# A change to a kernel

A Trainium2 kernel in raw Bass. Each change is traced through the code before it is run; then its result is given, and at the end why.

## The inputs

From the reference program:

~~~python
kernel_name = 'mk_adaln_d1_jaxref_r8_b32f40'
~~~

The reference program's inputs, by name, type and shape:

~~~text
L0_attn_u: float32 [4, 512, 128]
L0_attn_w_in: float32 [384, 128]
L0_attn_b_in: float32 [384]
L0_attn_conv_w: float32 [384, 3]
L0_attn_conv_b: float32 [384]
L0_attn_w1: float32 [64, 33]
L0_attn_b1: float32 [64]
L0_attn_w2: float32 [256, 64]
L0_attn_b2: float32 [256]
L0_attn_filt_bias: float32 [2, 128]
L0_attn_filt_decay: float32 [2, 128]
L0_attn_w_out: float32 [128, 128]
L0_attn_b_out: float32 [128]
L0_ffn_gate_weight: float32 [32, 128]
L0_ffn_e_score_correction_bias: float32 [32]
L0_ffn_experts_gate_up: float32 [32, 128, 128]
L0_ffn_experts_down: float32 [32, 128, 64]
L0_ffn_shared_gate_w: float32 [128, 128]
L0_ffn_shared_up_w: float32 [128, 128]
L0_ffn_shared_down_w: float32 [128, 128]
L0_c: float32 [4, 128]
L0_wmod: float32 [128, 768]
~~~

## The kernel

This version passes the check below. Parts that the changes do not touch are left out, as marked.

~~~python
from contextlib import ExitStack
import concourse.bass as bass
import numpy as np
from concourse import mybir
F32 = mybir.dt.float32
F32R = mybir.dt.float32r
U32 = mybir.dt.uint32
I32 = mybir.dt.int32
ALU = mybir.AluOpType
ACT = mybir.ActivationFunctionType
AX_X = mybir.AxisListType.X
P = 128
B, L, D = 4, 512, 128
NJ = L // P
NT = B * NJ
NK = NJ // 2
LH = L // 2
HB = B // 2
HW = HB * D
STEPS = 4
SLOTS = 3
ORDER = 2
GROUPS = ORDER + 1
EMB, HID = 33, 64
E, TOP_K, N_GROUP, TOPK_GROUP = 32, 6, 8, 4
GS = E // N_GROUP
ROUTED_SCALE = 2.5
INTER = 64
PAIRS = E // 2
NU = PAIRS + 1
EPS = 1e-5
MAX8 = 8
BIG = 3.0e38
FREQ = 10.0
ROUND = 1.5 * 2.0 ** 23
ROOT_BITS = float(0x5F3759DF)
TWO_PI = (6.28125, 1.9340515136718750e-03, 1.2556659146298881e-06)
PI = 3.1415925
USLOTS = 3
HSLOTS = 5
WSLOTS = 4
LAG = 3
SCALE_AT = (0, 1)
NORMED_AT = ((0, 2), (0, 4))
TURNED_AT = ((0, 6), (0, 9))
SCALED_AT = ((0, 6), (0, 9))
LOGITS_AT = ((0, 8), (0, 11))
LOGITS_COPIED_AT = ((0, 8), (0, 11))
ROUTE_AT = ((0, 6), (1, 1), (1, 8))
WEIGHTS_TURNED_AT = ((0, 13), (1, 7), (1, 14))
WEIGHTS_COPIED_AT = ((0, 13), (1, 7), (1, 14))
LATE_CHUNKS_AT = ((0, 1), (0, 2), (0, 4))
EARLY_CHUNKS = 2
CHUNK = 2
def build(nc, io, out):
    ctx = ExitStack()
    with ctx:
        def sem(name):
            return ctx.enter_context(nc.semaphore(name))
        def sb(name, shape, dt=F32):
            return ctx.enter_context(nc.sbuf_tensor(name, shape, dt))
        def overlay(region, *groups):
            got, most = {}, 0
            for group in groups:
                with ExitStack() as inner:
                    words = 0
                    for name, shape, dt in group:
                        got[name] = inner.enter_context(nc.sbuf_tensor(name, shape, dt))
                        words += int(np.prod(shape[1:]))
                    most = max(most, words)
            sb(region, [P, most + 16])
            return got
        GATE_BANKS, UP_BANKS = (0, 1, 4), (2, 3, 5)
        FILTER_ODD, FILTER_EVEN = (7, 3), (6, 2)
        STEP_ODD, STEP_EVEN = (4, 2), (5, 3)
        bank = [ctx.enter_context(nc.psum_tensor(f"bank{i}", [P, 512], F32)) for i in range(8)]
        x = sb("x", [P, B, NJ, D])
        fwd_hi = sb("fwd_hi", [P, 2, NK, 2, LH], F32R)
        fwd_lo = sb("fwd_lo", [P, 2, NK, 2, LH], F32R)
        inv_hi = sb("inv_hi", [P, 2, NK, 2, LH], F32R)
        inv_lo = sb("inv_lo", [P, 2, NK, 2, LH], F32R)
        weights = overlay(
            "region_weights",
            [("w_hi", [P, NU, 3, D], F32R), ("w_lo", [P, NU, 3, D], F32R)],
            [("not_used", [P, 2 * NU * 3 * D - B * L], F32), ("h_t", [P, B, L], F32)],
        )
        w_hi, w_lo, h_t = (weights[k] for k in ("w_hi", "w_lo", "h_t"))
        v = sb("v", [P, B, L])
        tok_hi = sb("tok_hi", [P, NJ, B, D], F32R)
        tok_lo = sb("tok_lo", [P, NJ, B, D], F32R)
        w_stage = sb("w_stage", [P, 2, CHUNK, 3, D])
        ident = sb("ident", [P, P])
        w_in_t = sb("w_in_t", [P, GROUPS * D])
        w_out_t = sb("w_out_t", [P, D])
        w_out_g = sb("w_out_g", [P, B, D])
        gate_w_t = sb("gate_w_t", [P, E])
        cols = sb("cols", [P, 15])
        tap_bias = sb("tap_bias", [P, 3, GROUPS])
        conv_bias = sb("conv_bias", [P, 3, GROUPS])
# ... lines 100 to 111 left out
        big = overlay(
            "region_spectra",
            [("decay", [P, NJ, ORDER * D], F32),
             ("wmod", [P, 6 * D], F32)],
            [("y_hi", [P, SLOTS, 2, 2 * HW], F32R), ("y_lo", [P, SLOTS, 2, 2 * HW], F32R), ("gap", [P, 16], F32),
# ... lines 117 to 120 left out
        mid = overlay(
            "region_gates",
            [("gates", [P, ORDER, B, L], F32)],
            [("xhat", [P, NT, D], F32), ("comb_t", [E, NT * P], F32)],
        )
# ... lines 126 to 136 left out
        filt = overlay(
            "region_filter",
            [("pos_t", [EMB + 1, L], F32), ("w1a", [EMB + 1, HID], F32), ("w2a", [HID + 1, ORDER * D], F32),
             ("wave", [HID + 1, L], F32)],
            [("filt_c", [P, ORDER, NJ, D], F32), ("filt_s", [P, ORDER, NJ, D], F32)],
            [("pair_weights", [P, WSLOTS, L], F32)],
        )
        filt_c, filt_s, pair_weights = filt["filt_c"], filt["filt_s"], filt["pair_weights"]
        decay, wmod, y_hi, y_lo, odd, folded = (
            big[k] for k in ( "decay", "wmod", "y_hi", "y_lo", "odd", "folded"))
        silu_g, act, act_hi, act_lo = (big[k] for k in ("silu_g", "act", "act_hi", "act_lo"))
        moe_t = big["moe_t"]
        silu_rep, ga, ga_sign, turns, angle = (
            small[k] for k in ("silu_rep", "ga", "ga_sign", "turns", "angle"))
        y, cross, even_odd = small["y"], small["cross"], small["even_odd"]
        scores, biased, group_max, group_left, group_in = (
            small[k] for k in ("scores", "biased", "group_max", "group_left", "group_in"))
        masked, left, top8, weight_sum, comb = (small[k] for k in ("masked", "left", "top8", "weight_sum", "comb"))
        pos_t, w1a, w2a, wave = (filt[k] for k in ("pos_t", "w1a", "w2a", "wave"))
        h_hi = tok_hi[:].rearrange("p j b d -> p (j b d)")[:, 0:NJ * ORDER * D].rearrange("p (j c) -> p j c", j=NJ)
        h_lo = tok_lo[:].rearrange("p j b d -> p (j b d)")[:, 0:NJ * ORDER * D].rearrange("p (j c) -> p j c", j=NJ)
        h_time = decay
        x_tiles = x[:].rearrange("p b j d -> p (b j) d")
        h2 = v
        h2_hi = tok_hi[:].rearrange("p j b d -> p (j b d)").rearrange("p (b l) -> p b l", b=B)
        h2_lo = tok_lo[:].rearrange("p j b d -> p (j b d)").rearrange("p (b l) -> p b l", b=B)
        SA, CA, GA, SB, CB, GB = range(6)
        DECAY, FBIAS, BOUT, CORR = slice(0, 256), slice(256, 512), slice(512, 640), slice(640, 672)
        mod_in, filt_in, const_in, proj_in, late_in = (
            sem(n) for n in ("mod_in", "filt_in", "const_in", "proj_in", "late_in"))
        pair_in = [sem(f"pair_in{i}") for i in range(WSLOTS)]
        x_in = [sem(f"x_in{b}") for b in range(B)]
        c_in, dft_in, inv_in, conv_bias_done = sem("c_in"), sem("dft_in"), sem("inv_in"), sem("conv_bias_done")
        n_chunks = -(-NU // CHUNK)
        w_in_sem = [sem(f"w_in{i}") for i in range(2)]
        silu_c_done, rep_done, mod_mm, ga_mm, ga_copied, mod_done, ga_done, zero_done = (
            sem(n) for n in ("silu_c_done", "rep_done", "mod_mm", "ga_mm", "ga_copied", "mod_done", "ga_done", "zero_done"))
        rstd_done, xhat_done, xhat_t, h_t_done = (
            sem(n) for n in ("rstd_done", "xhat_done", "xhat_t", "h_t_done"))
        proj_mm, mid_done, gates_done, v_done = (
            sem(n) for n in ("proj_mm", "mid_done", "gates_done", "v_done"))
        z_mm, angle_in, angle_done, wave_done, decay_done, h_mm, h_done, h_hi_done, h_lo_done, filt_done = (
            sem(n) for n in ("z_mm", "angle_in", "angle_done", "wave_done", "decay_done", "h_mm", "h_done",
                             "h_hi_done", "h_lo_done", "filt_done"))
        w_hi_done, w_lo_done = sem("w_hi_done"), sem("w_lo_done")
        v_t, tok_hi_done, tok_lo_done, odd_mm, even_mm, odd_copied, folded_done, prod_done = (
            sem(n) for n in ("v_t", "tok_hi_done", "tok_lo_done", "odd_mm", "even_mm", "odd_copied", "folded_done",
                             "prod_done"))
# ... lines 185 to 196 left out
        def chunk_units(q):
            return q * CHUNK, min(NU, (q + 1) * CHUNK)
        def unit(b, u):
            return NU * b + u + 1
        def before(u):
            return u - USLOTS if u >= USLOTS else max(r for r in range(NU) if r % USLOTS == u % USLOTS) - NU
        def half_slot(u):
            return HSLOTS - 1 if u == PAIRS else u % (HSLOTS - 1)
        def half_before(u):
            return max(r for r in range(-NU, u) if half_slot(r % NU) == half_slot(u))
        def conv_place(m):
            return (GROUPS - 1, m) if m < B else ((m - B) // B, m % B)
        def conv_out(m):
            return v[:, m] if m < B else gates[:, (m - B) // B, m % B]
        def conv_bank(m):
            return bank[2 + m if m < B else 6 + m % 2]
        def step_projections(s):
            return (B + 2 * s, B + 2 * s + 1)
        def step_batches(s):
            return range(HB * (s % 2), HB * (s % 2) + HB)
        def slot(s, kt):
            return (NK * s + kt) % SLOTS
        def slot_reader(s, kt):
            q = NK * s + kt - SLOTS
            return q // NK if q >= 0 else None
        @block.sync
        def _(sp):
            def load_x(b):
                sp.dma_start(x[:, b], io["x"][b].rearrange("(j p) d -> p j d", p=P)).then_inc(x_in[b], 16)
# ... lines 226 to 241 left out
            def load_weights(q):
                a, z = chunk_units(q)
                if q >= 2:
                    sp.wait_ge(w_lo_done, q - 1)
                sp.dma_start(w_stage[:, q % 2, 0:z - a], io["w_experts"][:, a:z]).then_inc(w_in_sem[q % 2], 16)
            for q in range(n_chunks - 1):
                load_weights(q)
            sp.wait_ge(prod_done, NK * STEPS)
            def store(b):
                sp.wait_ge(out_done, b)
                sp.dma_start(out[bass.ds(b - 1, 1)].rearrange("o (j p) d -> p (o j) d", p=P),
                             x[:, bass.ds(b - 1, 1)].rearrange("p o j d -> p (o j) d")).then_inc(stored, 16)
            def spread_weights(b, first):
                for u in range(PAIRS):
                    if not first or u >= WSLOTS:
                        sp.wait_ge(act_done, unit(b, u - WSLOTS if u >= WSLOTS else u - WSLOTS + PAIRS - NU))
                    for i in range(2):
                        e = 2 * u + i
# ... lines 260 to 276 left out
        def _(pool):
            chain = [0]
            def link(ins):
                chain[0] += 1
                ins.then_inc(pool_chain, 1)
                pool.wait_ge(pool_chain, chain[0])
# ... lines 283 to 295 left out
            link(te.tensor_tensor(ga[:], ga[:], ga_sign[:], ALU.mult))
            pool.wait_ge(proj_in, 64)
            link(te.tensor_tensor(w_out_g[:], ga[:], w_out_t[:].unsqueeze(1).to_broadcast([P, B, D]), ALU.mult))
            pool.wait_ge(const_in, 32)
            link(te.tensor_tensor(ga[:], ga[:], rows[:, BOUT].unsqueeze(1).to_broadcast([P, B, D]), ALU.mult))
            for b in range(B):
                pool.wait_ge(xhat_done, b + 1)
                te.tensor_tensor(x[:, b], x[:, b], ga[:, b].unsqueeze(1).to_broadcast([P, NJ, D]),
                                 ALU.add).then_inc(ga_done, 1)
            def split_weights(q):
                a, z = chunk_units(q)
                pool.wait_ge(w_hi_done, q + 1)
                if z * 3 * D > NU * 3 * D - B * L:
                    pool.wait_ge(proj_mm, GROUPS * B)
                te.tensor_tensor(w_lo[:, a:z], w_stage[:, q % 2, 0:z - a], w_hi[:, a:z].bitcast(F32),
                                 ALU.subtract).then_inc(w_lo_done, 1)
            def split_h2(b):
                pool.wait_ge(h2_hi_done, b + 1)
                te.tensor_tensor(h2_lo[:, b], h2[:, b], h2_hi[:, b].bitcast(F32),
                                 ALU.subtract).then_inc(h2_lo_done, 1)
            for q in range(EARLY_CHUNKS):
                split_weights(q)
            for s in range(STEPS):
                for kt in range(NK):
                    q = NK * s + kt
# ... lines 321 to 323 left out
                    te.tensor_tensor(even_odd[:, 0], y[:, kt, 0], y[:, kt, 1], ALU.add).then_inc(even_odd_done, 1)
                    te.tensor_tensor(even_odd[:, 1], y[:, kt, 0], y[:, kt, 1], ALU.subtract).then_inc(even_odd_done, 1)
                    for par in range(2):
                        pool.wait_ge(even_odd_done, 2 * q + par + 1)
                        pool.wait_ge(y_hi_done, 2 * q + par + 1)
                        te.tensor_tensor(y_lo[:, slot(s, kt), par], even_odd[:, par],
                                         y_hi[:, slot(s, kt), par].bitcast(F32), ALU.subtract).then_inc(y_lo_done, 1)
                if 1 <= s < STEPS - 1:
                    split_weights(EARLY_CHUNKS + s - 1)
            pool.wait_ge(y_lo_done, 2 * NK * STEPS)
            link(te.memset(group_max[:], BIG))
            link(te.memset(masked[:, :, 0:E], 0.0))
# ... lines 336 to 340 left out
            def experts(b):
                for u in range(NU):
                    pool.wait_ge(act_hi_done, unit(b, u))
                    nc.gpsimd.tensor_tensor(act_lo[:, half_slot(u)], act[:, u % USLOTS], act_hi[:, half_slot(u)].bitcast(F32),
                                            ALU.subtract).then_inc(act_lo_done, 1)
                    if isinstance(b, int) and (b, u) in LATE_CHUNKS_AT:
                        split_weights(n_chunks - len(LATE_CHUNKS_AT) + LATE_CHUNKS_AT.index((b, u)))
                    if isinstance(b, int) and (b, u) in SCALED_AT:
                        split_h2(HB + SCALED_AT.index((b, u)))
# ... lines 350 to 353 left out
        def _(act_e):
            sc = nc.scalar
            act_e.wait_ge(c_in, 16)
            sc.activation(silu_c[:], c_t[:], ACT.Silu).then_inc(silu_c_done, 1)
            act_e.wait_ge(z_mm, 1)
            sc.activation(angle[:], bank[6][0:HID, :], ACT.Copy, scale=FREQ).then_inc(angle_in, 1)
            act_e.wait_ge(ga_mm, 1)
            sc.activation(ga[:].rearrange("p b d -> p (b d)"), bank[7][:], ACT.Copy).then_inc(ga_copied, 1)
            act_e.wait_ge(const_in, 32)
            sc.activation(rows[:, DECAY], rows[:, DECAY], ACT.Exp).then_inc(act_chain, 1)
            act_e.wait_ge(act_chain, 1)
            for j in range(NJ):
                sc.activation(decay[:, j], rows[:, DECAY], ACT.Exp, scale=consts[:, j:j + 1]).then_inc(decay_done, 1)
            act_e.wait_ge(mod_done, 1)
            for b in range(B):
                act_e.wait_ge(xhat_t, b + 1)
                sc.activation(h_t[:, b], bank[b % 2][:], ACT.Identity, bias=modT[:, SA, b:b + 1],
                              scale=modT[:, CA, b:b + 1]).then_inc(h_t_done, 1)
            act_e.wait_ge(angle_done, 1)
            sc.activation(wave[0:HID], angle[:], ACT.Sin).then_inc(wave_done, 1)
            act_e.wait_ge(conv_bias_done, 1)
            def project(m):
                g, _ = conv_place(m)
                act_e.wait_ge(proj_mm, m + 1)
                for i, cut in enumerate((slice(0, 1), slice(1, L - 1), slice(L - 1, L))):
                    last = sc.activation(conv_out(m)[:, cut], conv_bank(m)[:, cut], ACT.Identity,
                                         bias=conv_bias[:, i, g:g + 1], scale=cols[:, 6 + g:7 + g])
                last.then_inc(mid_done, 1)
            for m in range(B):
                project(m)
            act_e.wait_ge(h_done, 1)
            sc.activation(h_hi, h_time[:], ACT.Copy).then_inc(h_hi_done, 1)
            def split_weights(q):
                a, z = chunk_units(q)
                act_e.wait_ge(w_in_sem[q % 2], 16 * (q // 2 + 1))
                sc.activation(w_hi[:, a:z], w_stage[:, q % 2, 0:z - a], ACT.Copy).then_inc(w_hi_done, 1)
            def copy_odd(q, bank_odd):
                act_e.wait_ge(odd_mm, q + 1)
                if q:
                    act_e.wait_ge(folded_done, 2 * q)
                sc.activation(odd[:], bank_odd[:], ACT.Copy).then_inc(odd_copied, 1)
            def split_tokens(s, b):
                act_e.wait_ge(v_t, HB * s + b % HB + 1)
                sc.activation(tok_hi[:, :, b], bank[b % 2][:].rearrange("p (j d) -> p j d", j=NJ),
                              ACT.Copy).then_inc(tok_hi_done, 1)
            copy_odd(0, bank[FILTER_ODD[0]])
            for b in range(HB):
                split_tokens(0, b)
            copy_odd(1, bank[FILTER_ODD[1]])
            for q in range(EARLY_CHUNKS):
                split_weights(q)
            def split_spectra(q):
                s, kt = divmod(q, NK)
                if slot_reader(s, kt) is not None:
                    act_e.wait_ge(inv_mm, HB * (slot_reader(s, kt) + 1))
                for par in range(2):
                    act_e.wait_ge(even_odd_done, 2 * q + par + 1)
                    sc.activation(y_hi[:, slot(s, kt), par], even_odd[:, par], ACT.Copy).then_inc(y_hi_done, 1)
            for s in range(STEPS):
                if s >= 2:
                    for b in step_batches(s):
                        split_tokens(s, b)
                    for m in step_projections(s):
                        project(m)
                if s:
                    split_spectra(NK * s - 1)
                copy_odd(NK + NK * s, bank[STEP_ODD[0]])
                if s < 2:
                    for m in step_projections(s):
                        project(m)
                if s == 0:
                    for b in step_batches(1):
                        split_tokens(1, b)
                copy_odd(NK + NK * s + 1, bank[STEP_ODD[1]])
                split_spectra(NK * s)
                if s < STEPS - 1:
                    split_weights(2 + s)
            split_spectra(NK * STEPS - 1)
            for q in range(STEPS + 1, n_chunks - len(LATE_CHUNKS_AT)):
                split_weights(q)
            def normalise(b):
                act_e.wait_ge(rstd_done, b + 1)
                for t in range(b * NJ, (b + 1) * NJ):
                    last = sc.activation(xhat[:, t], x_tiles[:, t], ACT.Identity, bias=bias_col[:, t:t + 1],
                                         scale=rstd[:, t:t + 1])
                last.then_inc(xhat_done, 1)
            def scale_by_channel(b):
                act_e.wait_ge(xhat_t, B + b + 1)
                sc.activation(h2[:, b], bank[b if b < HB else 7][:], ACT.Identity, bias=modT[:, SB, b:b + 1],
                              scale=modT[:, CB, b:b + 1]).then_inc(h2_done, 1)
                act_e.wait_ge(h2_done, b + 1)
                sc.activation(h2_hi[:, b], h2[:, b], ACT.Copy).then_inc(h2_hi_done, 1)
            def batch_scores(b):
                return scores[:, b * NJ:(b + 1) * NJ].rearrange("p t e -> p (t e)")
            def logits_out(b):
                act_e.wait_ge(logits_mm, b + 1)
                if b < HB:
                    sc.activation(batch_scores(b), bank[4][:, b * NJ * E:(b + 1) * NJ * E],
                                  ACT.Sigmoid).then_inc(scores_done, 1)
                else:
                    sc.activation(batch_scores(b), bank[7][:, 0:NJ * E], ACT.Copy).then_inc(logits_copied, 1)
                if b == B - 1:
                    act_e.wait_ge(logits_copied, B - HB)
                    late = scores[:, HB * NJ:NT].rearrange("p t e -> p (t e)")
                    sc.activation(late, late, ACT.Sigmoid).then_inc(scores_done, 2)
            def weights_by_expert(b):
                act_e.wait_ge(comb_tr, b + 1)
                sc.activation(comb_t[:, b * L:(b + 1) * L], bank[7 if b else 5][0:E, :],
                              ACT.Copy).then_inc(comb_t_done, 1)
            act_e.wait_ge(y_lo_done, 2 * NK * STEPS)
            normalise(0)
            scale_by_channel(0)
# ... lines 466 to 470 left out
            def high(b, d):
                act_e.wait_ge(act_done, unit(b, d))
                u = d % NU
                last_user = half_before(u) + d - u
                if not isinstance(b, int) or NU * b + last_user >= 0:
                    act_e.wait_ge(down_mm, unit(b, last_user))
                sc.activation(act_hi[:, half_slot(u)], act[:, u % USLOTS], ACT.Copy).then_inc(act_hi_done, 1)
            def moe_sum(b):
                act_e.wait_ge(down_mm, unit(b, -1))
                sc.activation(moe_t[:], bank[6][:], ACT.Copy, scale=modT[:, GB, bass.ds(b - 1, 1)]).then_inc(moe_done, 1)
            def experts(b, first):
                for u in range(NU):
                    if u == LAG and not first:
                        moe_sum(b)
                    act_e.wait_ge(gate_mm, unit(b, u))
                    sc.activation(silu_g[:, u % USLOTS], bank[GATE_BANKS[u % USLOTS]][:], ACT.Silu).then_inc(silu_done, 1)
                    if u >= 1 or not first:
                        high(b, u - 1)
# ... lines 489 to 506 left out
        def _(dve):
            ve = nc.vector
            chain = [0]
            def link(ins):
                chain[0] += 1
                ins.then_inc(dve_chain, 1)
                dve.wait_ge(dve_chain, chain[0])
            def tile_stats(b):
                for t in range(b * NJ, (b + 1) * NJ):
                    last = ve.bn_stats(stats[:, t], x_tiles[:, t])
                link(last)
                for t in range(b * NJ, (b + 1) * NJ):
                    last = ve.bn_aggr(mv[:, t], stats[:, t])
                link(last)
            def norm_scale(at):
                link(ve.tensor_scalar(var_eps[:, at], mv[:, at, 1], EPS, None, ALU.add))
                link(ve.tensor_scalar(rstd[:, at].bitcast(I32), var_eps[:, at].bitcast(I32), -0.5, ROOT_BITS,
                                      ALU.mult, ALU.add))
                for step in range(3):
                    link(ve.tensor_tensor(newton[:, at], rstd[:, at], rstd[:, at], ALU.mult))
                    link(ve.scalar_tensor_tensor(newton[:, at], newton[:, at], -0.5, var_eps[:, at], ALU.mult, ALU.mult))
                    last = ve.scalar_tensor_tensor(rstd[:, at], newton[:, at], 1.5, rstd[:, at], ALU.add, ALU.mult)
                    if step < 2:
                        link(last)
                return last
# ... lines 532 to 548 left out
            for b in range(B):
                for t in range(b * NJ, (b + 1) * NJ):
                    last = ve.tensor_scalar(xhat[:, t], x_tiles[:, t], mv[:, t, 0:1], rstd[:, t:t + 1],
                                            ALU.subtract, ALU.mult)
                last.then_inc(xhat_done, 1)
            dve.wait_ge(angle_in, 1)
# ... lines 555 to 562 left out
            link(ve.tensor_tensor(conv_bias[:, 1], tap_bias[:, 1], cols[:, 12:15], ALU.add))
            ve.tensor_tensor(conv_bias[:, 0], conv_bias[:, 1], tap_bias[:, 2], ALU.add)
            link(ve.tensor_tensor(conv_bias[:, 2], conv_bias[:, 1], tap_bias[:, 0], ALU.add))
            ve.tensor_tensor(conv_bias[:, 1], conv_bias[:, 2], tap_bias[:, 2], ALU.add).then_inc(conv_bias_done, 1)
            for j in range(NJ):
                dve.wait_ge(h_mm, j // 2 + 1)
                dve.wait_ge(decay_done, j + 1)
                link(ve.tensor_tensor(h_time[:, j], bank[6 + j // 2][:, (j % 2) * 256:(j % 2 + 1) * 256], decay[:, j],
                                      ALU.mult))
                last = ve.tensor_tensor(h_time[:, j], h_time[:, j], rows[:, FBIAS], ALU.add)
            last.then_inc(h_done, 1)
            dve.wait_ge(h_hi_done, 1)
            ve.tensor_tensor(h_lo, h_time[:], h_hi.bitcast(F32), ALU.subtract).then_inc(h_lo_done, 1)
            def outer_taps(m):
                g, _ = conv_place(m)
                dst, src = conv_out(m), conv_bank(m)
                dve.wait_ge(mid_done, m + 1)
                link(ve.scalar_tensor_tensor(dst[:, 1:L], src[:, 0:L - 1], cols[:, 3 + g:4 + g], dst[:, 1:L],
                                             ALU.mult, ALU.add))
                ve.scalar_tensor_tensor(dst[:, 0:L - 1], src[:, 1:L], cols[:, 9 + g:10 + g], dst[:, 0:L - 1],
                                        ALU.mult, ALU.add).then_inc(v_done if m < B else gates_done, 1)
            def fold(q, bank_even):
                dve.wait_ge(even_mm, q + 1)
                dve.wait_ge(odd_copied, q + 1)
                ve.tensor_tensor(folded[:, 0], bank_even[:], odd[:], ALU.add).then_inc(folded_done, 1)
                ve.tensor_tensor(folded[:, 1], bank_even[:], odd[:], ALU.subtract).then_inc(folded_done, 1)
                dve.wait_ge(folded_done, 2 * q + 2)
            def rotate(kt):
                two = lambda a: a.rearrange("p (n d) -> p n d", n=ORDER)
                for side in range(2):
                    hc, hs = (two(folded[:, side, i * HW:(i + 1) * HW]) for i in ((0, 1), (1, 0))[side])
                    i = 2 * kt + side
                    cos, sin, neg = (consts[:, 4 * a + i:4 * a + i + 1] for a in (1, 2, 3))
                    ve.tensor_scalar(filt_c[:, :, i], hc, cos, None, ALU.mult)
                    link(ve.tensor_scalar(filt_s[:, :, i], hs, cos, None, ALU.mult))
                    ve.scalar_tensor_tensor(filt_c[:, :, i], hs, sin, filt_c[:, :, i], ALU.mult, ALU.add)
                    ve.scalar_tensor_tensor(filt_s[:, :, i], hc, neg, filt_s[:, :, i], ALU.mult,
                                            ALU.add).then_inc(filt_done, 1)
            def split_tokens(s, b):
                dve.wait_ge(tok_hi_done, HB * s + b % HB + 1)
                ve.tensor_tensor(tok_lo[:, :, b], bank[b % 2][:].rearrange("p (j d) -> p j d", j=NJ),
                                 tok_hi[:, :, b].bitcast(F32), ALU.subtract).then_inc(tok_lo_done, 1)
            def multiply_spectra(s, kt):
                n, q = s // 2, NK * s + kt
                shape = [P, 2, 2 * HB, D]
                tiles = lambda a: a.rearrange("p i (r d) -> p i r d", d=D)
                f = lambda a: a[:, n, 2 * kt:2 * kt + 2].unsqueeze(2).to_broadcast(shape)
                if s:
                    dve.wait_ge(even_odd_done, 2 * (q - NK) + 2)
                ve.tensor_tensor(tiles(y[:, kt]), tiles(folded[:]), f(filt_c), ALU.mult)
                ve.tensor_tensor(tiles(cross[:]), tiles(folded[:]), f(filt_s), ALU.mult).then_inc(prod_done, 1)
            def add_products(s, kt):
                dve.wait_ge(prod_done, NK * s + kt + 1)
                for side in range(2):
                    for i in range(2):
                        dst = y[:, kt, side, i * HW:(i + 1) * HW]
                        last = ve.tensor_tensor(dst, dst, cross[:, side, (1 - i) * HW:(2 - i) * HW],
                                                ALU.subtract if i == side else ALU.add)
                last.then_inc(y_done, 1)
            def gate(s, b):
                by_parity = lambda a: a.rearrange("p (m par) -> p par m", par=2)
                dve.wait_ge(inv_mm, HB * s + b % HB + 1)
                ve.tensor_tensor(by_parity(v[:, b]), bank[6 + b % 2][:].rearrange("p (par m) -> p par m", par=2),
                                 by_parity(gates[:, s // 2, b]), ALU.mult).then_inc(v_done, 1)
            def residual(b):
                dve.wait_ge(attn_mm, b + 1)
                dve.wait_ge(ga_done, b + 1)
                ve.tensor_tensor(x[:, b].rearrange("p j d -> p (j d)"), bank[2 + b % 2][:],
                                 x[:, b].rearrange("p j d -> p (j d)"), ALU.add).then_inc(x1_done, 1)
            def second_norm(b, count):
                at = slice(b * NJ, (b + count) * NJ)
                link(norm_scale(at))
                ve.scalar_tensor_tensor(bias_col[:, at], mv[:, at, 0], -1.0, rstd[:, at],
                                        ALU.mult, ALU.mult).then_inc(rstd_done, count)
# ... lines 637 to 650 left out
            def route_experts(b):
                at = slice(b * NJ, (b + 1) * NJ)
                for s in range(GS):
                    last = ve.copy_predicated(masked[:, at, s:E:GS], group_in[:, at].bitcast(U32), biased[:, at, s:E:GS])
                link(last)
                for t in range(b * NJ, (b + 1) * NJ):
                    last = ve.max(top8[:, t], masked[:, t])
                link(last)
                for t in range(b * NJ, (b + 1) * NJ):
                    last = ve.match_replace(left[:, t], top8[:, t], masked[:, t], -BIG)
                link(last)
            def route_weights(b):
                at = slice(b * NJ, (b + 1) * NJ)
                link(ve.scalar_tensor_tensor(scores[:, at], left[:, at, 0:E], -BIG, scores[:, at], ALU.is_equal, ALU.mult))
                link(ve.tensor_reduce(weight_sum[:, at], scores[:, at], AX_X, ALU.add))
                link(ve.tensor_scalar(weight_sum[:, at], weight_sum[:, at], 1e-20, None, ALU.add))
                link(ve.reciprocal(weight_sum[:, at], weight_sum[:, at]))
                ve.scalar_tensor_tensor(comb[:, at], scores[:, at], ROUTED_SCALE,
                                        weight_sum[:, at].unsqueeze(2).to_broadcast([P, NJ, E]), ALU.mult,
                                        ALU.mult).then_inc(comb_done, 1)
            for m in range(B):
                outer_taps(m)
            for b in range(HB):
                split_tokens(0, b)
            for kt in range(NK):
                if kt:
# ... lines 677 to 681 left out
            for s in range(STEPS):
                for kt in range(NK):
                    if NK * s + kt:
                        dve.wait_ge(y_done, NK * s + kt)
                    fold(NK + NK * s + kt, bank[STEP_EVEN[kt]])
                    if s and kt == NK - 1:
                        for b in step_batches(s - 1):
                            gate(s - 1, b)
                    multiply_spectra(s, kt)
                    if s + kt == 0 or (1 <= s < STEPS - 1 and kt == NK - 1):
                        for b in step_batches(s + 1):
                            split_tokens(s + 1, b)
                    add_products(s, kt)
                    if s + kt == 0:
                        for m in step_projections(0):
                            outer_taps(m)
                if s < STEPS - 1:
                    for m in step_projections(s + 1):
                        outer_taps(m)
            for b in range(HB):
                residual(b)
                dve.wait_ge(x1_done, b + 1)
                tile_stats(b)
                second_norm(b, 1)
            gate(STEPS - 1, HB)
            dve.wait_ge(tables_done, 1)
            route_groups(0)
            route_experts(0)
            route_weights(0)
            gate(STEPS - 1, B - 1)
            for b in range(HB, B):
                residual(b)
# ... lines 714 to 716 left out
            def output(b):
                dve.wait_ge(moe_tr, b)
                done = x[:, bass.ds(b - 1, 1)].rearrange("p o j d -> p (o j d)")
                ve.tensor_tensor(done, bank[7][:], done, ALU.add).then_inc(out_done, 1)
            def experts(b, first):
                for u in range(NU):
                    dve.wait_ge(silu_done, unit(b, u))
                    dve.wait_ge(up_mm, unit(b, u))
                    if not first or u >= USLOTS:
                        dve.wait_ge(act_lo_done, unit(b, before(u)))
                    if u < PAIRS:
# ... lines 728 to 731 left out
                        ve.tensor_tensor(act[:, u % USLOTS], pair_weights[:, u % WSLOTS], act[:, u % USLOTS],
                                         ALU.mult).then_inc(act_done, 1)
                    else:
                        ve.tensor_tensor(act[:, u % USLOTS], bank[UP_BANKS[u % USLOTS]][:], silu_g[:, u % USLOTS],
                                         ALU.mult).then_inc(act_done, 1)
# ... lines 737 to 751 left out
        def _(pe):
            te = nc.tensor
            def three(dst, stat, mov, start, stop):
                (sh, sl), (mh, ml) = stat, mov
                te.matmul(dst, sl, mh, start=start, stop=False)
                te.matmul(dst, sh, ml, start=False, stop=False)
                return te.matmul(dst, sh, mh, start=False, stop=stop)
            def halves(hi, lo, *at):
                return hi[at], lo[at]
            pe.wait_ge(mod_in, 16)
            pe.wait_ge(silu_c_done, 1)
# ... lines 763 to 774 left out
            def turn_norm(b, norm):
                late = norm and b >= HB
                pe.wait_ge(xhat_done, norm * B + b + 1)
                if not norm and b >= 2:
                    pe.wait_ge(h_t_done, b - 1)
                if late and b > HB:
                    pe.wait_ge(logits_copied, b - HB)
                for j in range(NJ):
                    last = te.transpose(bank[7 if late else b % 2][:, j * P:(j + 1) * P], xhat[:, b * NJ + j], ident[:])
                last.then_inc(xhat_t, 1)
            def project(m):
                g, b = conv_place(m)
                if m < B:
                    pe.wait_ge(h_t_done, b + 1)
                elif m == B:
                    pe.wait_ge(folded_done, 2)
                elif m == B + 2:
                    pe.wait_ge(gates_done, 2)
                te.matmul(conv_bank(m)[:], w_in_t[:, g * D:(g + 1) * D], h_t[:, b], start=True,
                          stop=True).then_inc(proj_mm, 1)
            def forward(even, odd_bank, kt, moving):
                for par, dst, done in ((1, odd_bank, odd_mm), (0, even, even_mm)):
                    for part in range(2):
                        for j in range(NK):
                            last = three(dst[:, part * HW:(part + 1) * HW],
                                         halves(fwd_hi, fwd_lo, slice(None), par, j, part, slice(kt * P, (kt + 1) * P)),
                                         moving(par * NK + j), j == 0, j == NK - 1)
                    last.then_inc(done, 1)
            for b in range(B):
                turn_norm(b, 0)
            for m in range(2):
                project(m)
            pe.wait_ge(wave_done, 1)
            pe.wait_ge(zero_done, 1)
            pe.wait_ge(ga_copied, 1)
            for j in range(NJ):
                last = te.matmul(bank[6 + j // 2][:, (j % 2) * 256:(j % 2 + 1) * 256], wave[:, j * P:(j + 1) * P], w2a[:],
                                 start=True, stop=True)
                if j % 2:
                    last.then_inc(h_mm, 1)
            for m in range(2, B):
                project(m)
            pe.wait_ge(h_lo_done, 1)
            pe.wait_ge(dft_in, 32)
            for kt in range(NK):
                if kt:
                    pe.wait_ge(v_done, 2)
                forward(bank[FILTER_EVEN[kt]], bank[FILTER_ODD[kt]], kt, lambda t: (h_hi[:, t], h_lo[:, t]))
            def to_tokens(s):
                for b in step_batches(s):
                    pe.wait_ge(v_done, HB * s + b % HB + 1)
                    if s:
                        pe.wait_ge(tok_lo_done, HB * s + b % HB - 1)
                    for j in range(NJ):
                        par, jj = divmod(j, NK)
                        last = te.transpose(bank[b % 2][:, j * P:(j + 1) * P],
                                            v[:, b, 2 * P * jj + par:2 * P * (jj + 1):2], ident[:])
                    last.then_inc(v_t, 1)
            def step_forward(s):
                b = step_batches(s)[0]
                pe.wait_ge(tok_lo_done, HB * (s + 1))
                for kt in range(NK):
                    if s:
                        pe.wait_ge(folded_done, 2 * (NK * s + kt) + 2)
                    elif kt:
                        pe.wait_ge(folded_done, 2 * NK)
                    else:
                        pe.wait_ge(v_done, B)
                    forward(bank[STEP_EVEN[kt]], bank[STEP_ODD[kt]], kt, lambda t: (tok_hi[:, t, b:b + HB], tok_lo[:, t, b:b + HB]))
            def back(s, b):
                i = b % HB
                if s < STEPS - 1:
                    pe.wait_ge(gates_done, 2 * (s + 1) + i + 1)
                if s:
                    pe.wait_ge(v_done, B + HB * (s - 1) + i + 1)
                for par in range(2):
                    for kt in range(NK):
                        pe.wait_ge(y_lo_done, 2 * (NK * s + kt) + par + 1)
                        for part in range(2):
                            at = slice(part * HW + i * D, part * HW + (i + 1) * D)
                            last = three(bank[6 + i][:, par * LH:(par + 1) * LH],
                                         halves(y_hi, y_lo, slice(None), slot(s, kt), par, at),
                                         halves(inv_hi, inv_lo, slice(None), par, kt, part),
                                         kt + part == 0, kt + part == NK)
                    if par == 0 and (s, b) == (STEPS - 1, HB):
                        turn_norm(0, 1)
                last.then_inc(inv_mm, 1)
            def attention_out(b):
                pe.wait_ge(v_done, (ORDER * B) + b + 1)
                pe.wait_ge(ga_done, b + 1)
                if b >= 2:
                    pe.wait_ge(x1_done, b - 1)
                for j in range(NJ):
                    last = te.matmul(bank[2 + b % 2][:, j * D:(j + 1) * D], v[:, b, j * P:(j + 1) * P], w_out_g[:, b],
                                     start=True, stop=True)
                last.then_inc(attn_mm, 1)
            def logits(b):
                pe.wait_ge(h2_done, b + 1)
                if b == 1:
                    pe.wait_ge(scores_done, b)
                for j in range(NJ):
                    dst = bank[4][:, (b * NJ + j) * E:(b * NJ + j + 1) * E] if b < HB else bank[7][:, j * E:(j + 1) * E]
                    last = te.matmul(dst, h2[:, b, j * P:(j + 1) * P], gate_w_t[:], start=True, stop=True)
                last.then_inc(logits_mm, 1)
            def weights_by_expert(b):
                pe.wait_ge(comb_done, b + 1)
                if b == 1:
                    pe.wait_ge(logits_copied, B - HB)
                if b >= 2:
                    pe.wait_ge(comb_t_done, b)
                    pe.wait_ge(out_done, 1)
                for j in range(NJ):
                    last = te.transpose(bank[7 if b else 5][0:E, j * P:(j + 1) * P], comb[:, b * NJ + j], ident[:])
                last.then_inc(comb_tr, 1)
            for s in range(STEPS):
                to_tokens(s)
                if s >= 2:
                    for m in step_projections(s):
                        project(m)
                step_forward(s)
                if s < 2:
                    for m in step_projections(s):
                        project(m)
                if s == 1:
                    pe.wait_ge(inv_in, 32)
                if s:
                    for b in step_batches(s - 1):
                        back(s - 1, b)
            for b in range(HB):
                attention_out(b)
            back(STEPS - 1, HB)
            pe.wait_ge(late_in, 16)
            logits(0)
            back(STEPS - 1, HB + 1)
            turn_norm(1, 1)
            attention_out(HB)
# ... lines 911 to 914 left out
            def down(b, d):
                u = d % NU
                if u == 0 and (not isinstance(b, int) or b > 0):
                    pe.wait_ge(moe_done, b)
                pe.wait_ge(act_lo_done, unit(b, d))
                three(bank[6][:], halves(w_hi, w_lo, slice(None), u, 2), (act_hi[:, half_slot(u)], act_lo[:, half_slot(u)]),
                      u == 0, u == NU - 1).then_inc(down_mm, 1)
            def turn_sum(b):
                pe.wait_ge(moe_done, b)
                if isinstance(b, int) and b == 1:
                    pe.wait_ge(comb_t_done, 2)
                for j in range(NJ):
                    last = te.transpose(bank[7][:, j * P:(j + 1) * P], moe_t[:, j * P:(j + 1) * P], ident[:])
                last.then_inc(moe_tr, 1)
            def experts(b, first):
                tokens = (h2_hi[:, bass.ds(b, 1)].rearrange("p o l -> p (o l)"),
                          h2_lo[:, bass.ds(b, 1)].rearrange("p o l -> p (o l)"))
                for u in range(NU):
                    if not first or u >= USLOTS:
                        pe.wait_ge(act_done, unit(b, before(u)))
# ... lines 935 to 937 left out
                    if first:
                        pe.wait_ge(w_lo_done, u // CHUNK + 1)
                    three(bank[GATE_BANKS[u % USLOTS]][:], halves(w_hi, w_lo, slice(None), u, 0), tokens, True, True).then_inc(gate_mm, 1)
                    if first and u < B - HB:
                        pe.wait_ge(x1_done, HB + u + 1)
                    three(bank[UP_BANKS[u % USLOTS]][:], halves(w_hi, w_lo, slice(None), u, 1), tokens, True, True).then_inc(up_mm, 1)
                    if not first or u >= LAG:
                        down(b, u - LAG)
# ... lines 946 to 965 left out
def kernel(**inputs):
# ... lines 967 to 1006 left out
    for name, a in arrays.items():
        feed[f"in_{name}"] = _np.ascontiguousarray(a)
        args[name] = nc.dram_tensor(f"in_{name}", a.shape, _mybir.dt.from_np(a.dtype), kind="ExternalInput").ap()
    out = nc.dram_tensor("out_0", (B, L, D), _mybir.dt.float32, kind="ExternalOutput").ap()
# ... lines 1011 to 1014 left out
~~~

## The check

Each version is built for the chip and then run in the instruction-level simulator with its race detector on. The run must end, and the outputs must be finite and agree with the reference within bounds. A version can fail by a data race, a semaphore race, a deadlock, NaN or inf, wrong values, a read of memory that it has not written, or a refusal by the build. The simulator fills memory that was never written with NaN and refuses most reads of bytes that still belong to an earlier tile.

## Change 1, to the kernel above

~~~diff
--- before.py
+++ after.py
@@ -79,12 +79,14 @@
         fwd_lo = sb("fwd_lo", [P, 2, NK, 2, LH], F32R)
         inv_hi = sb("inv_hi", [P, 2, NK, 2, LH], F32R)
         inv_lo = sb("inv_lo", [P, 2, NK, 2, LH], F32R)
+        SETUP_WORDS = 2 * NJ * ORDER * D + B * L
         weights = overlay(
             "region_weights",
             [("w_hi", [P, NU, 3, D], F32R), ("w_lo", [P, NU, 3, D], F32R)],
-            [("not_used", [P, 2 * NU * 3 * D - B * L], F32), ("h_t", [P, B, L], F32)],
+            [("not_used", [P, 2 * NU * 3 * D - SETUP_WORDS], F32), ("h_hi", [P, NJ, ORDER * D], F32R),
+             ("h_lo", [P, NJ, ORDER * D], F32R), ("h_t", [P, B, L], F32)],
         )
-        w_hi, w_lo, h_t = (weights[k] for k in ("w_hi", "w_lo", "h_t"))
+        w_hi, w_lo, h_hi, h_lo, h_t = (weights[k] for k in ("w_hi", "w_lo", "h_hi", "h_lo", "h_t"))
         v = sb("v", [P, B, L])
         tok_hi = sb("tok_hi", [P, NJ, B, D], F32R)
         tok_lo = sb("tok_lo", [P, NJ, B, D], F32R)
@@ -153,8 +155,6 @@
             small[k] for k in ("scores", "biased", "group_max", "group_left", "group_in"))
         masked, left, top8, weight_sum, comb = (small[k] for k in ("masked", "left", "top8", "weight_sum", "comb"))
         pos_t, w1a, w2a, wave = (filt[k] for k in ("pos_t", "w1a", "w2a", "wave"))
-        h_hi = tok_hi[:].rearrange("p j b d -> p (j b d)")[:, 0:NJ * ORDER * D].rearrange("p (j c) -> p j c", j=NJ)
-        h_lo = tok_lo[:].rearrange("p j b d -> p (j b d)")[:, 0:NJ * ORDER * D].rearrange("p (j c) -> p j c", j=NJ)
         h_time = decay
         x_tiles = x[:].rearrange("p b j d -> p (b j) d")
         h2 = v
@@ -209,7 +209,7 @@
         def conv_out(m):
             return v[:, m] if m < B else gates[:, (m - B) // B, m % B]
         def conv_bank(m):
-            return bank[2 + m if m < B else 6 + m % 2]
+            return bank[2 + m if m < B else m % 2 if m in step_projections(1) else 6 + m % 2]
         def step_projections(s):
             return (B + 2 * s, B + 2 * s + 1)
         def step_batches(s):
@@ -305,7 +305,7 @@
             def split_weights(q):
                 a, z = chunk_units(q)
                 pool.wait_ge(w_hi_done, q + 1)
-                if z * 3 * D > NU * 3 * D - B * L:
+                if z * 3 * D > NU * 3 * D - SETUP_WORDS:
                     pool.wait_ge(proj_mm, GROUPS * B)
                 te.tensor_tensor(w_lo[:, a:z], w_stage[:, q % 2, 0:z - a], w_hi[:, a:z].bitcast(F32),
                                  ALU.subtract).then_inc(w_lo_done, 1)
@@ -379,10 +379,11 @@
                     last = sc.activation(conv_out(m)[:, cut], conv_bank(m)[:, cut], ACT.Identity,
                                          bias=conv_bias[:, i, g:g + 1], scale=cols[:, 6 + g:7 + g])
                 last.then_inc(mid_done, 1)
-            for m in range(B):
+            for m in range(B - 1):
                 project(m)
             act_e.wait_ge(h_done, 1)
-            sc.activation(h_hi, h_time[:], ACT.Copy).then_inc(h_hi_done, 1)
+            sc.activation(h_hi[:], h_time[:], ACT.Copy).then_inc(h_hi_done, 1)
+            project(B - 1)
             def split_weights(q):
                 a, z = chunk_units(q)
                 act_e.wait_ge(w_in_sem[q % 2], 16 * (q // 2 + 1))
@@ -415,15 +416,18 @@
                         split_tokens(s, b)
                     for m in step_projections(s):
                         project(m)
+                if s == 1:
+                    copy_odd(NK + NK * s, bank[STEP_ODD[0]])
                 if s:
                     split_spectra(NK * s - 1)
-                copy_odd(NK + NK * s, bank[STEP_ODD[0]])
+                if s != 1:
+                    copy_odd(NK + NK * s, bank[STEP_ODD[0]])
+                if s == 0:
+                    for b in step_batches(1):
+                        split_tokens(1, b)
                 if s < 2:
                     for m in step_projections(s):
                         project(m)
-                if s == 0:
-                    for b in step_batches(1):
-                        split_tokens(1, b)
                 copy_odd(NK + NK * s + 1, bank[STEP_ODD[1]])
                 split_spectra(NK * s)
                 if s < STEPS - 1:
@@ -572,7 +576,7 @@
                 last = ve.tensor_tensor(h_time[:, j], h_time[:, j], rows[:, FBIAS], ALU.add)
             last.then_inc(h_done, 1)
             dve.wait_ge(h_hi_done, 1)
-            ve.tensor_tensor(h_lo, h_time[:], h_hi.bitcast(F32), ALU.subtract).then_inc(h_lo_done, 1)
+            ve.tensor_tensor(h_lo[:], h_time[:], h_hi[:].bitcast(F32), ALU.subtract).then_inc(h_lo_done, 1)
             def outer_taps(m):
                 g, _ = conv_place(m)
                 dst, src = conv_out(m), conv_bank(m)
@@ -692,10 +696,10 @@
                         for b in step_batches(s + 1):
                             split_tokens(s + 1, b)
                     add_products(s, kt)
-                    if s + kt == 0:
-                        for m in step_projections(0):
+                    if (s, kt) in ((0, 1), (1, 0)):
+                        for m in step_projections(s):
                             outer_taps(m)
-                if s < STEPS - 1:
+                if 1 <= s < STEPS - 1:
                     for m in step_projections(s + 1):
                         outer_taps(m)
             for b in range(HB):
@@ -788,8 +792,6 @@
                     pe.wait_ge(h_t_done, b + 1)
                 elif m == B:
                     pe.wait_ge(folded_done, 2)
-                elif m == B + 2:
-                    pe.wait_ge(gates_done, 2)
                 te.matmul(conv_bank(m)[:], w_in_t[:, g * D:(g + 1) * D], h_t[:, b], start=True,
                           stop=True).then_inc(proj_mm, 1)
             def forward(even, odd_bank, kt, moving):
@@ -816,15 +818,15 @@
                 project(m)
             pe.wait_ge(h_lo_done, 1)
             pe.wait_ge(dft_in, 32)
-            for kt in range(NK):
-                if kt:
-                    pe.wait_ge(v_done, 2)
+            def filter_forward(kt):
                 forward(bank[FILTER_EVEN[kt]], bank[FILTER_ODD[kt]], kt, lambda t: (h_hi[:, t], h_lo[:, t]))
             def to_tokens(s):
                 for b in step_batches(s):
                     pe.wait_ge(v_done, HB * s + b % HB + 1)
                     if s:
                         pe.wait_ge(tok_lo_done, HB * s + b % HB - 1)
+                    if s == 2:
+                        pe.wait_ge(gates_done, 2 + b % HB + 1)
                     for j in range(NJ):
                         par, jj = divmod(j, NK)
                         last = te.transpose(bank[b % 2][:, j * P:(j + 1) * P],
@@ -843,7 +845,9 @@
                     forward(bank[STEP_EVEN[kt]], bank[STEP_ODD[kt]], kt, lambda t: (tok_hi[:, t, b:b + HB], tok_lo[:, t, b:b + HB]))
             def back(s, b):
                 i = b % HB
-                if s < STEPS - 1:
+                if s == 0:
+                    pe.wait_ge(gates_done, i + 1)
+                elif s < STEPS - 1:
                     pe.wait_ge(gates_done, 2 * (s + 1) + i + 1)
                 if s:
                     pe.wait_ge(v_done, B + HB * (s - 1) + i + 1)
@@ -886,14 +890,21 @@
                 for j in range(NJ):
                     last = te.transpose(bank[7 if b else 5][0:E, j * P:(j + 1) * P], comb[:, b * NJ + j], ident[:])
                 last.then_inc(comb_tr, 1)
-            for s in range(STEPS):
-                to_tokens(s)
+            filter_forward(0)
+            to_tokens(0)
+            filter_forward(1)
+            step_forward(0)
+            to_tokens(1)
+            for m in step_projections(0):
+                project(m)
+            for s in range(1, STEPS):
                 if s >= 2:
+                    to_tokens(s)
                     for m in step_projections(s):
                         project(m)
                 step_forward(s)
-                if s < 2:
-                    for m in step_projections(s):
+                if s == 1:
+                    for m in step_projections(1):
                         project(m)
                 if s == 1:
                     pe.wait_ge(inv_in, 32)
~~~

### Trace

1. Hunks in order.
- Overlay: `SETUP_WORDS` = 2·4·2·128 + 4·512 = 4096; `h_hi`, `h_lo` become F32R tensors in `region_weights`, ahead of `h_t`.
- The views of `tok_hi`/`tok_lo` named `h_hi`/`h_lo` go.
- `conv_bank`: projections 6, 7 move from banks 6, 7 to banks 0, 1.
- Pool `split_weights`: threshold for the `proj_mm` wait.
- ACT: `project(3)` after the `h_hi` copy; at s=1 `copy_odd(4)` before `split_spectra(1)`; at s=0 `split_tokens(1, b)` before `project(4)`, `project(5)`.
- DVE: `h_lo[:]`; taps 4, 5 move to (0,1), taps 6, 7 to (1,0).
- PE: `gates_done` 2 wait at m=6 removed; filter's `v_done` 2 wait removed; `to_tokens(2)` gains `gates_done` 3, 4; `back(0)` waits `gates_done` 1, 2; new issue order.

2. Layout. The first group holds 2·17·3·128 = 13056 words, with `w_lo` from word 6528. The second: `not_used` 8960, `h_hi` 8960–9984, `h_lo` 9984–11008, `h_t` 11008–13056. The sum is again 13056, so the region does not grow and `h_t` does not move. `w_hi` ends at 6528, below the setup data.

3. Can a `w_lo` write hit `h_hi`? Setup starts at offset 2432 inside `w_lo`. Chunks end at z=2, 4, 6, 8: z·384 = 768, 1536, 2304, 3072. The test `z * 3 * D > 6528 - 4096` first holds at q=3, and q=2 ends at 2304, short of 2432. Chunks from 3 on wait `proj_mm` 12, which follows both filter forwards and all twelve projections on PE. The Trainium skill states that matmuls start and complete in program order, so the filter's reads are over.

4. Does that earlier wait deadlock? Pool reaches chunk 3 at the end of s=2 and needs `project(11)`, in PE's s=3 before `step_forward(3)`. PE gets there after `back(1)` (`y_lo_done` up to 8, Pool's s=1) and `to_tokens(3)`: `v_done` 7, 8 from `gate(1)`, `tok_lo_done` 5, 6 from `split_tokens(2)`. Neither needs chunk 3. Loads: chunk 4 waits `w_lo_done` 3, given at Pool's s=1, so ACT's `split_weights(4)` at s=2 proceeds; chunk 5 waits `w_lo_done` 4 and ACT consumes it after s=3. No cycle.

5. New operands. `h_hi[:]` is [P, 4, 256], like `h_time[:]`; `h_hi[:, t]` is [P, 256], the width of `dst[:, part*HW:(part+1)*HW]`. The dtype stays F32R. ACT writes `h_hi`, DVE waits `h_hi_done` and writes `h_lo`, PE waits `h_lo_done`. Both are written before the first read. Putting `project(3)` after the copy: `h_done` needs the h matmuls, which PE issues before `project(2)`, and nothing in the DVE h loop waits on `mid_done`.

6. Filter start. `filter_forward(0)` writes banks 7, 6, whose h data DVE has read before `h_lo_done`. `to_tokens(0)` writes banks 0, 1 after `v_done` 1, 2; ACT's `h_t` reads there ended by `h_t_done` 4, awaited by `project(3)`. `filter_forward(1)` writes banks 3, 2, used by projections 1, 0. The removed wait protected them; is it lost? `to_tokens(0)`, issued before it, waits `v_done` 2 for b=1. Covered. ACT's writes to `tok_hi` while the filter runs no longer touch `h_hi`.

7. Step 0. `step_forward(0)` waits `tok_lo_done` 2; kt=0 into banks 4, 5 waits `v_done` 4, the taps of projections 2, 3; kt=1 into banks 2, 3 waits `folded_done` 4, both filter folds. ACT runs `copy_odd(0)`, two token splits, `copy_odd(1)`; DVE runs taps 0–3, token splits, then the folds. The token splits need only `filter_forward(0)` and `to_tokens(0)`, both ahead on PE. A few lines of DVE's filter loop are left out, but the order of its folds is unchanged.

8. `to_tokens(1)` writes banks 0, 1 after `tok_lo_done` 1, 2, so the readers of step 0 are done (DVE itself waits `tok_hi_done`). `project(4)`, `project(5)` write banks 6, 7 after `folded_done` 2: fold 0 read bank 6 and had waited `odd_copied` 1 for bank 7.
ACT at s=0: `copy_odd(2)`, token splits (`v_t` 3, 4), projects 4, 5 (`proj_mm` 5, 6), `copy_odd(3)`. This matches PE's order. DVE: fold 2, multiply, token splits, add, fold 3, multiply, add, taps 4, 5. Fold 3 needs `odd_copied` 4, which lies after projects 4, 5 on ACT; those need no DVE tap.

9. Projections 6, 7 in banks 0, 1. Is the lost `gates_done` 2 wait needed? It guarded banks 6, 7, not used now. Banks 0, 1 were last read by token splits of batches 2, 3; `step_forward(1)`, ahead of `project(6)`, waits `tok_lo_done` 4. Next writer: `to_tokens(2)`, with `gates_done` 3 for bank 0 and 4 for bank 1. Counts run m−3: tap 6 gives 3, tap 7 gives 4. The increment sits on the second tap and the first is linked, so both reads are done; ACT's read precedes `mid_done`. No same-bank access of two engines remains.

10. `back(0)` in banks 6, 7: the last readers are taps 4, 5, that is `gates_done` 1, 2, exactly `i + 1`. `gate(0, b)` reads `gates[:, 0, 0]` and `[:, 0, 1]`, which the same counts cover through `inv_mm`. `gate(1, b)` reads m=6, 7; `back(1)` waits `gates_done` 5, 6, higher. `project(8)`, `project(9)` rewrite banks 6, 7 after `to_tokens(2)` waited `v_done` 5, 6, the `gate(0)` reads.

11. Cycle check around s=1. ACT: `copy_odd(4)` (`odd_mm` 5, `folded_done` 8), `split_spectra(1)`, projects 6, 7, `copy_odd(5)`. PE `step_forward(1)` needs `folded_done` 6 and 8, both available before DVE's s=1. `split_spectra(1)` needs Pool's q=1 sums, from `y_done` 2 of (0,1). DVE (1,0): fold 4 (`odd_copied` 5), multiply (`even_odd_done` 2), add, taps 6, 7 (`mid_done` 7, 8). ACT reaches those without anything later from DVE. `copy_odd(5)` needs `folded_done` 10, issued before the taps.
At (1,1), `gate(0)` needs `inv_mm` 1, 2: `back(0)` wants `y_lo_done` 4, fed by `split_spectra(1)`. Then `split_tokens(2)` needs `to_tokens(2)`: `v_done` 5, 6 and `gates_done` 3, 4 both lie earlier on DVE. No cycle.

12. Taps count: 4, 5 at (0,1); 6, 7 at (1,0); 8, 9 after s=1; 10, 11 after s=2. Each runs once, in order, so `mid_done` and `gates_done` indices hold. Each of `gates_done`, `mid_done`, `proj_mm` is raised by one engine. Overwriting `odd` early by `copy_odd(4)` is guarded by `folded_done` 8.

13. Weighing: every moved bank and buffer has a closing wait, and no cycle was found. The riskiest new access is `to_tokens(2)` writing banks 0, 1 over projections 6, 7, closed by `pe.wait_ge(gates_done, 2 + b % HB + 1)`. The left-out lines add slight doubt. The forecast is a pass.

Verdict before the run: it passes the check (chance of passing: 91 in 100).

### Result

The version passed the check.

## Why change 1 passed

A near version failed with a data race:

~~~text
RaceCondition: Single-core race (core 0)
WRITE(tok_hi) without proper synchronization with prior op READ(tok_hi) which is PE instruction #76, but this WRITE is only synchronized with PE instructions through #63.
Prior Instruction I-2498 :  PE Matmult out=[dt.float32@bank3_set+256:[[512, 128], [1, 256]]] in=[dt.float32r@tok_hi_set+512:[[2048, 128], [1, 256]], dt.float32r@fwd_hi_set+1408:[[2048, 128], [1, 128]]] start_tensor_calc=False stop_tensor_calc=False tile_size=(128, 128) tile_position=(0, 0) 
[cut]
~~~

From that version to this one (the hunks that bear on the fault; 2 others are left out):

~~~diff
--- before.py
+++ after.py
@@ -80,10 +80,12 @@
         inv_hi = sb("inv_hi", [P, 2, NK, 2, LH], F32R)
         inv_lo = sb("inv_lo", [P, 2, NK, 2, LH], F32R)
+        SETUP_WORDS = 2 * NJ * ORDER * D + B * L
         weights = overlay(
             "region_weights",
             [("w_hi", [P, NU, 3, D], F32R), ("w_lo", [P, NU, 3, D], F32R)],
-            [("not_used", [P, 2 * NU * 3 * D - B * L], F32), ("h_t", [P, B, L], F32)],
+            [("not_used", [P, 2 * NU * 3 * D - SETUP_WORDS], F32), ("h_hi", [P, NJ, ORDER * D], F32R),
+             ("h_lo", [P, NJ, ORDER * D], F32R), ("h_t", [P, B, L], F32)],
         )
-        w_hi, w_lo, h_t = (weights[k] for k in ("w_hi", "w_lo", "h_t"))
+        w_hi, w_lo, h_hi, h_lo, h_t = (weights[k] for k in ("w_hi", "w_lo", "h_hi", "h_lo", "h_t"))
         v = sb("v", [P, B, L])
         tok_hi = sb("tok_hi", [P, NJ, B, D], F32R)
@@ -154,6 +156,4 @@
         masked, left, top8, weight_sum, comb = (small[k] for k in ("masked", "left", "top8", "weight_sum", "comb"))
         pos_t, w1a, w2a, wave = (filt[k] for k in ("pos_t", "w1a", "w2a", "wave"))
-        h_hi = tok_hi[:].rearrange("p j b d -> p (j b d)")[:, 0:NJ * ORDER * D].rearrange("p (j c) -> p j c", j=NJ)
-        h_lo = tok_lo[:].rearrange("p j b d -> p (j b d)")[:, 0:NJ * ORDER * D].rearrange("p (j c) -> p j c", j=NJ)
         h_time = decay
         x_tiles = x[:].rearrange("p b j d -> p (b j) d")
@@ -306,5 +306,5 @@
                 a, z = chunk_units(q)
                 pool.wait_ge(w_hi_done, q + 1)
-                if z * 3 * D > NU * 3 * D - B * L:
+                if z * 3 * D > NU * 3 * D - SETUP_WORDS:
                     pool.wait_ge(proj_mm, GROUPS * B)
                 te.tensor_tensor(w_lo[:, a:z], w_stage[:, q % 2, 0:z - a], w_hi[:, a:z].bitcast(F32),
~~~

The weak place is the interval in which `filter_forward(1)` still reads `h_hi` and `h_lo`. The new order puts `to_tokens(0)` between the two filter passes, so its `v_t` increments come before `filter_forward(1)`. ACT's `split_tokens(0, b)` waits only for `v_t` and then writes `tok_hi`.

In the near version `h_hi` was a view of `tok_hi`. The message shows this: a write of `tok_hi`, likely that token split, is synchronized with PE only through #63, while PE #76 reads `tok_hi_set+512` into bank3. That is `FILTER_ODD[1]` with t = 2 (2·256 = 512), so the read belongs to `filter_forward(1)`.

The original kernel issued both filter passes before `to_tokens(0)`, so `v_t` covered those reads.

Here `("h_hi", [P, NJ, ORDER * D], F32R)` and `h_lo` have their own words in `region_weights`, and the token splits touch other bytes. Those words overlap `w_lo` from offset 2432, so `if z * 3 * D > NU * 3 * D - SETUP_WORDS:` makes chunks from 3 on wait for `proj_mm` 12.

The rule, from the code and the message, is that a wait orders only the PE work up to its increment, not reads issued after it.

On a chip. No chip run of this version is shown, and a pass in the simulator leaves that open.

The trace in hindsight. The forecast was right. Step 6 decided it: "ACT's writes to `tok_hi` while the filter runs no longer touch `h_hi`"; steps 2 and 3 closed the new home (8960 to 11008, chunk 3 at 3072 > 2432). "This matches PE's order" in step 8 is too strong: PE raises `odd_mm` 4 for `copy_odd(3)` in `step_forward(0)`, ahead of `to_tokens(1)` and projections 4 and 5, which is harmless because none of those waits on `copy_odd(3)`. Step 13 ranked `to_tokens(2)` over banks 0 and 1 as riskiest; the near run broke at the token write instead, which step 6 had closed. Step 7 rested partly on left-out lines of DVE's filter loop. The pass settles, for the simulator, its fold order and the cycle checks of steps 4 and 11.

To carry over. When a producer is moved ahead of a later reader on the same queue, check whether its semaphore used to protect that reader's buffer from an overwrite, views of a shared tensor included. If the buffer is moved instead, recompute the guard on whatever overlaps its new place.
